# A change to a kernel

A Trainium2 kernel in Tile for eight cores. Each change is traced through the code before it is run; then its result is given, and at the end why.

## The inputs

From the reference program:

~~~python
kernel_name = 'mk_xattn_ffn_d1_seqx_r4_cc21e9'
~~~

The reference program's inputs, by name, type and shape, before any split over the cores:

~~~text
x: bfloat16 [32, 128, 1024]
ctx_4096: bfloat16 [32, 128, 1024]
L0_xattn_Wq: bfloat16 [128, 128]
L0_xattn_bq: bfloat16 [128]
L0_xattn_Wk: bfloat16 [128, 128]
L0_xattn_bk: bfloat16 [128]
L0_xattn_Wv: bfloat16 [128, 128]
L0_xattn_bv: bfloat16 [128]
L0_xattn_Wo: bfloat16 [128, 128]
L0_xattn_bo: bfloat16 [128]
L0_ffn_gate_w: bfloat16 [8, 1024]
L0_ffn_lora_A: bfloat16 [8, 64, 1024]
L0_ffn_lora_B: bfloat16 [8, 1024, 64]
~~~

## The kernel

This version passes the check below.

~~~python
import numpy as np
import ml_dtypes
import concourse.bass as bass
import concourse.tile as tile
from concourse import mybir
from concourse.kernels.custom_comms.operand import DstId, remote_transfer
from concourse.libnrt import (
    PhysicalAddress,
    get_dma_mask_from_physical,
    logical_to_physical_core_id,
)
BF = mybir.dt.bfloat16
F32 = mybir.dt.float32
ALU = mybir.AluOpType
ACTF = mybir.ActivationFunctionType
AX = mybir.AxisListType
NB = 4
T = 1024
EPS = 1e-5
def input_shard_spec():
    return {
        "x": (("core_a", "core_b", "hbm"), None, None),
        "ctx_4096": (("core_a", "core_b", "hbm"), None, None),
        "L0_ffn_lora_A": (None, None, ("core_a", "core_b", "hbm")),
        "L0_ffn_lora_B": (None, ("core_a", "core_b", "hbm"), None),
        "L0_ffn_gate_w": (None, ("core_a", "core_b", "hbm")),
    }
def _consts():
    p = np.arange(128)
    ident = np.eye(128, dtype=np.float32)
    i = (p % 32)[:, None]
    k = np.arange(16)[None, :]
    late = np.where((k <= i - 1) & (k >= i - 16), 0.0, -1e30)
    early = np.where(i < 16, np.where(k >= i, 0.0, -1e30), np.where(k <= i - 17, 0.0, -1e30))
    heads = (p[:, None] // 16 == p[None, :] // 16).astype(np.float32)
    padm = np.zeros((128, 2, 128), np.float32)
    padm[0, 0] = np.where((p % 8 == 0) & (p // 8 < 8), -1.0, 0.0)
    padm[0, 1] = np.where((p % 8 == 0) & (p // 8 >= 8), -1.0, 0.0)
    return np.concatenate([ident, early, late, heads, padm.reshape(128, 256)], axis=1).astype(ml_dtypes.bfloat16)
def _arm_route(arm):
    rank = arm.logical % 8
    first = logical_to_physical_core_id(arm.logical - rank, arm.node_id_4, trn_type="TRN2")
    to = PhysicalAddress.from_phys(first, node_id=arm.node_id_4)
    mask = get_dma_mask_from_physical(arm.pa.phys, first) if rank else 0
    return rank, to, mask
def kernel(tc, ins, outs):
    nc = tc.nc
    x, ctx, out = ins["x"], ins["ctx_4096"], outs[0]
    cdram = nc.inline_tensor(_consts(), name="kconsts")
    ALLC = [list(range(8))]
    ET = mybir.EngineType
    PE, SP, POOL, ACT, DVE = ET.PE, ET.SP, ET.Pool, ET.Activation, ET.DVE
    with (
        tc.sbuf_pool(name="const", bufs=1) as cp,
        tc.sbuf_pool(name="work", bufs=2) as wk,
        tc.sbuf_pool(name="small", bufs=3) as sm,
        tc.psum_pool(name="psS", bufs=2) as psS,
        tc.psum_pool(name="psT", bufs=2) as psT,
        tc.psum_pool(name="psA", bufs=1) as psA,
        tc.psum_pool(name="psB", bufs=1) as psB,
        tc.psum_pool(name="psP", bufs=1) as psP,
        tc.psum_pool(name="psF", bufs=1) as psF,
    ):
        nc.scalar.preload_act_table_set("natural_log_exp_and_others")
        def bank(pool):
            names = {id(psA): "pa", id(psB): "pb", id(psP): "pp", id(psF): "pf", id(psT): "pt", id(psS): "S"}
            return pool.tile([128, 512], F32, name=names[id(pool)])
        def bank_bf(pool):
            return bank(pool)[:].bitcast(BF).rearrange("p (i d) -> p i d", d=128)
        cst = cp.tile([128, 128 + 32 + 128 + 256], BF, name="cst")
        ident = cst[:, 0:128]
        mask = cst[:, 128:160].rearrange("p (s k) -> p s k", s=2)
        heads = cst[:, 160:288]
        padm = cst[:, 288:544].rearrange("p (n t) -> p n t", n=2)
        w_nat = cp.tile([128, 4, 128], BF, name="w_nat")
        wT = cp.tile([128, 4, 128], BF, name="wT")
        xs = [cp.tile([128, T], BF, name=f"x{b}") for b in range(NB)]
        cs = [cp.tile([128, 1152], BF, name=f"c{b}") for b in range(NB)]
        bcol = cp.tile([128, 4], BF, name="bcol")
        bvb = cp.tile([128, 128], BF, name="bvb")
        a_nat = cp.tile([128, 4, 128], BF, name="a_nat")
        b_nat = cp.tile([128, 8, 64], BF, name="b_nat")
        g_nat = cp.tile([8, 128], BF, name="g_nat")
        kbd = [cp.tile([128, 8, 1040], BF, name=f"kbd{i}") for i in range(2)]
        vbd = [cp.tile([128, 8, 3, 8, 48], BF, name=f"vbd{i}") for i in range(2)]
        qlo = [cp.tile([128, 32, 32], BF, name=f"qlo{i}") for i in range(2)]
        qhi = [cp.tile([128, 32, 32], BF, name=f"qhi{i}") for i in range(2)]
        fmine = cp.tile([128, 1032], BF, name="fmine")
        fw = cp.tile([128, 8, 1032], BF, name="fw")
        zcol = cp.tile([128, 1], F32, name="zcol")
        epsc = cp.tile([128, 1], F32, name="epsc")
        bq4 = cp.tile([128, 1], F32, name="bq4")
        bkf = cp.tile([128, 1], F32, name="bkf")
        bof = cp.tile([128, 1], F32, name="bof")
        def load_w(n, w):
            nc.sync.dma_start(out=w_nat[:, n, :], in_=ins["L0_xattn_" + w][:, :])
        def load_b(n, w):
            nc.sync.dma_start(out=bcol[:, n:n + 1], in_=ins["L0_xattn_" + w][:].rearrange("(p o) -> p o", o=1))
        def load_c(b):
            nc.sync.dma_start(out=cs[b][:, 8:1032], in_=ctx[b])
        def load_x(b):
            nc.sync.dma_start(out=xs[b][:], in_=x[b])
        def load_ffn():
            nc.sync.dma_start(out=a_nat[:], in_=ins["L0_ffn_lora_A"][:, :, :].flatten_outer_dims().rearrange("(p c) d -> p c d", c=4))
            nc.sync.dma_start(out=b_nat[:], in_=ins["L0_ffn_lora_B"][:, :, :].rearrange("e p r -> p e r"))
            nc.sync.dma_start(out=g_nat[:], in_=ins["L0_ffn_gate_w"][:, :])
        def kflat(i, h):
            return kbd[i][:, h, :].bitcast(F32)
        def vflat(i, k):
            return vbd[i][:, k].rearrange("p b c d -> p (b c d)").bitcast(F32)
        def pads(b):
            nc.vector.memset(cs[b][:, 0:8], 0.0)
            nc.vector.memset(cs[b][:, 1032:1152], 0.0)
        def transpose_w(n, pool, eng):
            p = bank_bf(pool)
            nc.tensor.transpose(p[:, 0, :], w_nat[:, n, :], ident)
            (nc.scalar.copy if eng == "act" else nc.vector.tensor_copy)(wT[:, n, :], p[:, 0, :])
        def ln_stats(st, src, hf):
            nc.vector.bn_stats(st[:, hf, :], src[:, 512 * hf:512 * (hf + 1)])
        def ln_moments(st):
            mv = sm.tile([128, 2], F32, name="mv")
            nc.vector.bn_aggr(mv[:], st[:])
            return mv
        def ln_scale(mv):
            lv = sm.tile([128, 1], F32, name="lv")
            nc.scalar.activation(lv[:], mv[:, 1:2], ACTF.Ln, bias=epsc[:, 0:1])
            rstd = sm.tile([128, 1], F32, name="rstd")
            nc.scalar.activation(rstd[:], lv[:], ACTF.Exp, scale=-0.5)
            return mv, rstd
        def ln_apply(dst, src, scale):
            mv, rstd = scale
            nc.vector.tensor_scalar(dst, src, mv[:, 0:1], rstd[:, 0:1], op0=ALU.subtract, op1=ALU.mult)
        class Batch:
            def __init__(self, b):
                self.b = b
                self.kb, self.vb, self.ql, self.qh = kbd[b % 2], vbd[b % 2], qlo[b % 2], qhi[b % 2]
                self.xt, self.ct = xs[b], cs[b]
            def ln1a(self):
                st = sm.tile([128, 2, 6], F32, name="stats")
                for hf in range(2):
                    ln_stats(st, self.xt, hf)
                self.mv1 = ln_moments(st)
            def ln1s(self):
                self.sc1 = ln_scale(self.mv1)
            def ln1b(self):
                self.xn = wk.tile([128, T], BF, name="xn")
                ln_apply(self.xn[:], self.xt[:], self.sc1)
            def perm(self):
                self.cperm = wk.tile([128, 9, 16, 8], BF, name="cperm")
                nc.gpsimd.tensor_copy(self.cperm[:], self.ct[:].rearrange("c (g b k) -> c g k b", b=8, k=16))
            def K(self, hf, pool=None):
                if hf == 0:
                    self.ks = wk.tile([128, T], BF, name="ks")
                pk = bank(pool or psP)
                nc.tensor.matmul(pk[:], wT[:, 0, :], self.ct[:, 8 + 512 * hf:8 + 512 * (hf + 1)], start=True, stop=True)
                nc.scalar.activation(self.ks[:, 512 * hf:512 * (hf + 1)], pk[:], ACTF.Identity, bias=bkf[:, 0:1])
            def kdma(self, *engs):
                for h in range(8):
                    engs[h % len(engs)].dma_start(out=self.kb[16 * h:16 * h + 16, h, 8:1032], in_=self.ks[16 * h:16 * h + 16, :])
            def V(self, gt, pool=None):
                if gt == 0:
                    self.vt = wk.tile([128, 3, 8, 16, 3], BF, name="vt")
                pv = bank(pool or psP)
                for g in range(3):
                    G = 3 * gt + g
                    edge = G in (0, 8)
                    nc.tensor.matmul(
                        pv[:, 128 * g:128 * (g + 1)],
                        self.cperm[:, G].rearrange("c k b -> c (k b)"),
                        wT[:, 1, :], start=True, stop=not edge)
                    if edge:
                        nc.tensor.matmul(pv[:, 128 * g:128 * (g + 1)], padm[:, G // 8, :], bvb[:],
                                         start=False, stop=True)
                nc.scalar.copy(
                    self.vt[:, gt, :, :, :].rearrange("p h d g -> p g (h d)"),
                    pv[:, 0:384].rearrange("p (g n) -> p g n", g=3))
            def vdma(self, eng):
                for h in range(8):
                    eng.dma_start(
                        out=self.vb[16 * h:16 * h + 16, :, :, h, :],
                        in_=self.vt[:, :, h, :, :].rearrange("p t d g -> p t (d g)"))
            def Q(self, hf, pool=None):
                if hf == 0:
                    self.qs = wk.tile([128, 32, 32], BF, name="qs")
                pq = bank(pool or psP)
                nc.tensor.matmul(pq[:], wT[:, 2, :], self.xn[:, 512 * hf:512 * (hf + 1)], start=True, stop=True)
                nc.scalar.activation(self.qs[:, 16 * hf:16 * (hf + 1), :].rearrange("p a b -> p (a b)"), pq[:],
                                     ACTF.Identity, bias=bq4[:, 0:1], scale=0.25)
            def qhalves(self, hf, eng):
                w = slice(16 * hf, 16 * (hf + 1))
                eng.tensor_copy(self.ql[:, w, 0:16], self.qs[:, w, 0:16])
                eng.tensor_copy(self.qh[:, w, 16:32], self.qs[:, w, 16:32])
            def S(self, qt):
                if qt == 0:
                    self.at = wk.tile([128, 2, T], BF, name="at")
                    self.E = {}
                    self.SS = {}
                S = self.SS[qt] = bank(psS)[:].rearrange("p (s g n) -> p s g n", s=2, g=2)
                nc.tensor.matmul(
                    S.rearrange("p s g n -> p s (g n)").rearrange("p s (m k) -> p s m k", k=16), ident,
                    mask.unsqueeze(2).broadcast_to([128, 2, 16, 16]),
                    start=True, stop=False, skip_group_check=True)
                for g in range(2):
                    for i in range(3):
                        for jj in range(4):
                            j = 8 * qt + 4 * g + jj
                            s, q_, blk = ((0, self.ql, 2 * j), (0, self.qh, 2 * j + 2), (1, self.qs, 2 * j + 1))[i]
                            nc.tensor.matmul(
                                S[32 * jj:32 * jj + 32, s, g, :].rearrange("p (h k) -> p h k", k=16),
                                q_[:, j, :], self.kb[:, :, 16 * blk:16 * blk + 16],
                                start=False, stop=False, skip_group_check=True,
                                tile_position=(0, 32 * jj))
                self.nm = sm.tile([128, 16], BF, name="nm")
                nc.vector.tensor_reduce(
                    self.nm[:], S.rearrange("p s g (h k) -> p (g h) s k", k=16), axis=AX.XY, op=ALU.max, negate=True)
            def N(self, qt):
                S = self.SS[qt]
                nc.tensor.matmul(
                    S.rearrange("p s g (h k) -> p s (g h) k", k=16), ident,
                    self.nm[:].unsqueeze(1).unsqueeze(3).broadcast_to([128, 2, 16, 16]),
                    start=False, stop=True, skip_group_check=True)
                E = self.E[qt] = wk.tile([128, 2, 2, 128], BF, name="E")
                nc.scalar.activation(E[:], S, ACTF.Exp)
            def X(self, qt):
                pt = bank_bf(psT)
                for s in range(2):
                    for g in range(2):
                        nc.tensor.transpose(pt[:, 2 * s + g, :], self.E[qt][:, s, g, :], ident)
                nc.vector.tensor_copy(
                    self.at[:, :, 256 * qt:256 * (qt + 1)].rearrange("p s (g q) -> p s g q", g=2),
                    pt[:, 0:4, :].rearrange("p (s g) q -> p s g q", s=2))
            def Z(self, hf):
                self.pz = pz = bank(psB)
                for s in range(2):
                    nc.tensor.matmul(pz[:], heads, self.at[:, s, 512 * hf:512 * (hf + 1)], start=(s == 0), stop=(s == 1))
            def A(self, hf):
                pz = self.pz
                lz = wk.tile([128, 512], F32, name="lz")
                nc.scalar.activation(lz[:], pz[:], ACTF.Ln)
                rz = wk.tile([128, 512], BF, name="rz")
                nc.scalar.activation(rz[:], lz[:], ACTF.Exp, scale=-1.0)
                pa = bank(psA)
                def av(blk, s, q0, q1, start=False, stop=False):
                    G, bb = blk // 8, blk % 8
                    nc.tensor.matmul(
                        pa[:, q0 - 512 * hf:q1 - 512 * hf],
                        self.vb[:, bb, G // 3, :, :].rearrange("p h (d g) -> p (h d) g", g=3)[:, :, G % 3],
                        self.at[:, s, q0:q1], start=start, stop=stop, skip_group_check=True)
                for jj in range(16):
                    j = 16 * hf + jj
                    av(2 * j + 1, 1, 32 * j, 32 * j + 32, start=(jj == 0))
                for jj in range(17):
                    j = 16 * hf + jj
                    lo, hi = max(32 * j - 16, 512 * hf), min(32 * j + 16, 512 * (hf + 1))
                    av(2 * j, 0, lo, hi, stop=(jj == 16))
                self.ao = wk.tile([128, 512], BF, name="ao")
                nc.vector.tensor_tensor(self.ao[:], pa[:], rz[:], op=ALU.mult)
            def O(self, hf):
                if hf == 0:
                    self.x2 = wk.tile([128, T], BF, name="x2")
                    self.st2 = sm.tile([128, 2, 6], F32, name="stats")
                po = bank(psB)
                nc.tensor.matmul(po[:], wT[:, 3, :], self.ao[:], start=True, stop=True)
                c = slice(512 * hf, 512 * (hf + 1))
                nc.vector.scalar_tensor_tensor(self.x2[:, c], po[:], bof[:, 0:1], self.xt[:, c], op0=ALU.add, op1=ALU.add)
                ln_stats(self.st2, self.x2, hf)
                if hf == 1:
                    self.mv2 = ln_moments(self.st2)
            def O1(self):
                self.sc2 = ln_scale(self.mv2)
            def O2(self):
                self.x2n = wk.tile([128, T], BF, name="x2n")
                ln_apply(self.x2n[:], self.x2[:], self.sc2)
            def FT(self):
                self.x2nT = wk.tile([128, 8, 128], BF, name="x2nT")
                pt = bank_bf(psT)
                for i in range(8):
                    nc.tensor.transpose(pt[:, i, :], self.x2n[:, 128 * i:128 * (i + 1)], ident)
                nc.scalar.copy(self.x2nT[:], pt)
            def FG(self):
                pl = bank(psF)
                for i in range(8):
                    nc.tensor.matmul(pl[:, 0:8], self.x2nT[:, i, :], fw[:, i, 1024:1032], start=(i == 0), stop=(i == 7))
                lg = sm.tile([128, 8], F32, name="lg")
                nc.vector.tensor_copy(lg[:], pl[:, 0:8])
                top = sm.tile([128, 8], F32, name="top")
                nc.vector.max(top[:], lg[:])
                nt = sm.tile([128, 1], F32, name="nt")
                nc.vector.tensor_scalar(nt[:], top[:, 0:1], -1.0, None, op0=ALU.mult)
                ex = sm.tile([128, 8], F32, name="ex")
                nc.scalar.activation(ex[:], lg[:], ACTF.Exp, bias=nt[:, 0:1])
                self.route = lg, top, ex
            def FG2(self):
                lg, top, ex = self.route
                sel = sm.tile([128, 8], F32, name="sel")
                ssum = sm.tile([128, 1], F32, name="ssum")
                nc.vector.scalar_tensor_tensor(sel[:], lg[:], top[:, 1:2], ex[:], op0=ALU.is_ge, op1=ALU.mult, accum_out=ssum[:])
                rs = sm.tile([128, 1], F32, name="rs")
                nc.vector.reciprocal(rs[:], ssum[:])
                self.wx = wk.tile([128, 8, 16], BF, name="wx")
                nc.scalar.mul(self.wx[:], sel[:].unsqueeze(2).broadcast_to([128, 8, 16]), rs[:, 0:1])
            def FH(self, part):
                if part == 0:
                    self.ph = bank(psF)
                for c in (0, 1) if part == 0 else (2, 3):
                    for i in range(8):
                        nc.tensor.matmul(self.ph[:, 128 * c:128 * (c + 1)], fw[:, i, 128 * c:128 * (c + 1)],
                                         self.x2nT[:, i, :], start=(i == 0), stop=(i == 7))
            def FW(self):
                pw = bank(psT)
                nc.tensor.matmul(pw[:, 0:128], self.wx[:].rearrange("p e r -> p (e r)"), ident, start=True, stop=True)
                self.wf = wf = wk.tile([128, 128], BF, name="wf")
                nc.scalar.copy(wf[:], pw[:, 0:128])
            def FW2(self):
                wf = self.wf
                self.hw = wk.tile([128, 4, 128], BF, name="hw")
                nc.vector.tensor_tensor(self.hw[:], self.ph[:].rearrange("p (c t) -> p c t", c=4),
                                        wf[:].unsqueeze(1).broadcast_to([128, 4, 128]), op=ALU.mult)
            def FY(self, hf, pool=None):
                py = bank(pool or psF)
                for c in range(4):
                    nc.tensor.matmul(py[:], self.hw[:, c, :], fw[:, 4 * hf:4 * hf + 4, 512 + 128 * c:640 + 128 * c],
                                     start=(c == 0), stop=(c == 3))
                c = slice(512 * hf, 512 * (hf + 1))
                nc.vector.tensor_tensor(self.xt[:, c], py[:], self.x2[:, c], op=ALU.add)
        def ffn_weights():
            pt = bank_bf(psT)
            bflat = b_nat[:].rearrange("p e r -> p (e r)").rearrange("p (q c) -> p q c", c=4)
            for c in range(4):
                nc.tensor.transpose(pt[:, c, :], a_nat[:, c, :], ident)
            for c in range(4):
                nc.tensor.transpose(pt[:, 4 + c, :], bflat[:, :, c], ident)
            nc.vector.tensor_copy(fmine[:, 0:1024], pt.rearrange("p i d -> p (i d)"))
            pt2 = bank_bf(psF)
            nc.tensor.transpose(pt2[:, 0, 0:8], g_nat[:], cst[0:8, 0:8])
            nc.vector.tensor_copy(fmine[:, 1024:1032], pt2[:, 0, 0:8])
            cc.remote_dma_broadcast_einops(fw[:], fmine[:], remote_sem=cc.sems[0], repeat="R p f -> S p R f")
            cc.wait_inc(cc.sems[0], 16, acquire=[fw[:]])
        out4 = out[:, :, :].rearrange("(r n) p f -> n r p f", n=NB)
        widths = [T] * (NB - 1) + [T // 2] * 2
        bufs = [nc.dram_tensor(f"recv{i}", [7, 128, w], BF) for i, w in enumerate(widths)]
        cols = [(b, 0, T) for b in range(NB - 1)] + [(NB - 1, 0, T // 2), (NB - 1, T // 2, T)]
        def deliver(send=(), store=()):
            for arm in tc.SwitchCoreId([POOL, SP], n=256):
                rank, to, mask = _arm_route(arm)
                if rank:
                    for i in send:
                        b, lo, hi = cols[i]
                        cc.remote_dma_fused([remote_transfer(
                            dst_ids=[DstId(rid=to.rid, pnc=to.pnc)], dma_engine_mask=mask,
                            remote_sem=cc.sems[1 + i].sem, src=xs[b][:, lo:hi], dst=bufs[i][rank - 1])])
                else:
                    for i in store:
                        b, lo, hi = cols[i]
                        nc.sync.dma_start(out=out4[b, 0][:, lo:hi], in_=xs[b][:, lo:hi])
                        cc.wait_inc(cc.sems[1 + i], 3 * 16 + 4 * 8, acquire=[bufs[i][:, :, :]])
                        nc.sync.dma_start(out=out4[b, 1:8][:, :, lo:hi], in_=bufs[i][:, :, :])
        with (
            tc.collective(replica_groups=ALLC, shared_outs=[fw[:]] + [t[:, :, :] for t in bufs],
                          sems=1 + len(bufs)) as cc,
            tc.manual_schedule(engines={PE, SP, POOL, ACT, DVE}),
        ):
            B = [Batch(b) for b in range(NB)]
            load_c(0)
            load_w(0, "Wk")
            nc.sync.dma_start(out=cst[:], in_=cdram[:, :])
            load_b(0, "bk")
            load_x(0)
            load_w(1, "Wv")
            load_w(2, "Wq")
            load_b(2, "bq")
            nc.sync.dma_start(out=bvb[:], in_=ins["L0_xattn_bv"][:].rearrange("(o f) -> o f", o=1).broadcast_to([128, 128]))
            load_c(1)
            load_w(3, "Wo")
            load_b(1, "bv")
            load_b(3, "bo")
            load_x(1)
            nc.vector.memset(zcol[:], 0.0)
            nc.vector.memset(epsc[:], EPS)
            pads(0)
            for h in range(8):
                if h % 2 == 0:
                    nc.vector.memset(kflat(0, h), 0.0)
                else:
                    nc.scalar.copy(kflat(0, h), zcol[:].broadcast_to([128, 520]))
            for h in range(7):
                nc.gpsimd.memset(vflat(0, h), 0.0)
            nc.scalar.copy(vflat(0, 7), zcol[:].broadcast_to([128, 576]))
            def zero_q(i, eng):
                eng.memset(qlo[i][:].bitcast(F32)[:, :, 8:16], 0.0)
                eng.memset(qhi[i][:].bitcast(F32)[:, :, 0:8], 0.0)
            zero_q(0, nc.vector)
            B[0].perm()
            def warm(n, pool):
                p = bank(pool)
                for _ in range(n):
                    nc.tensor.matmul(p[:], kbd[0][:, 0, 0:128], kbd[0][:, 0, 0:512], start=True, stop=True)
            warm(7, psS)
            transpose_w(0, psA, "act")
            nc.vector.tensor_copy(bkf[:], bcol[:, 0:1])
            B[0].K(0, psP)
            B[0].K(1, psB)
            B[0].kdma(nc.sync, nc.gpsimd)
            B[0].ln1a()
            transpose_w(1, psT, "dve")
            transpose_w(2, psF, "dve")
            nc.vector.tensor_scalar(bq4[:], bcol[:, 2:3], 0.25, None, op0=ALU.mult)
            B[0].ln1s()
            B[0].ln1b()
            B[0].V(0, psA)
            B[0].V(1, psP)
            B[0].V(2, psB)
            B[0].vdma(nc.gpsimd)
            B[0].Q(0, psT)
            B[0].Q(1, psF)
            for b in range(1, NB):
                pads(b)
            for h in range(2):
                nc.vector.memset(kflat(1, h), 0.0)
            for hf in range(2):
                B[0].qhalves(hf, nc.vector)
            for h in range(2, 6):
                nc.scalar.copy(kflat(1, h), zcol[:].broadcast_to([128, 520]))
            B[1].ln1a()
            load_ffn()
            for b in range(2, NB):
                load_c(b)
                load_x(b)
            warm(6, psS)
            def wo_setup():
                transpose_w(3, psF, "dve")
                pb = bank(psB)
                nc.tensor.matmul(pb[:, 0:1], wT[:, 3, :], bcol[:, 1:2], start=True, stop=True)
                nc.vector.tensor_tensor(bof[:], pb[:, 0:1], bcol[:, 3:4], op=ALU.add)
            prev = None
            def slot(b, q, x0, x1, x2):
                nonlocal prev
                for f in x0:
                    f()
                B[b].S(q)
                if prev:
                    B[prev[0]].X(prev[1])
                for f in x1:
                    f()
                B[b].N(q)
                prev = (b, q)
                for f in x2:
                    f()
            def second_kbd():
                for h in range(6, 8):
                    nc.vector.memset(kflat(1, h), 0.0)
            def second_vbd():
                for h in range(8):
                    nc.gpsimd.memset(vflat(1, h), 0.0)
            L = lambda f, *a: (lambda: f(*a))
            for b in range(NB):
                me = B[b]
                nx = B[b + 1] if b + 1 < NB else None
                n2 = B[b + 2] if b + 2 < NB else None
                p1 = B[b - 1] if b >= 1 else None
                p2 = B[b - 2] if b >= 2 else None
                x = [[[], [], []] for _ in range(4)]
                def put(q, i, *fs):
                    x[q][i] += fs
                if p2:
                    put(0, 0, p2.FW2)
                if nx:
                    put(0, 1, nx.perm)
                if b == 0:
                    put(0, 1, second_kbd, L(zero_q, 1, nc.gpsimd), second_vbd, L(nx.K, 0), nx.ln1s, nx.ln1b)
                if p2:
                    put(0, 1, L(p2.FY, 0))
                if nx:
                    put(0, 1 if b else 2, L(nx.K, 1), L(nx.kdma, nc.sync))
                if p1:
                    put(0, 1, L(p1.Z, 1))
                    put(0, 2, L(p1.A, 1))
                if nx:
                    put(1, 1, L(nx.V, 0))
                if b == 0:
                    put(1, 1, wo_setup)
                if p2:
                    put(1, 1, L(p2.FY, 1))
                if p1:
                    put(1, 1, L(p1.O, 1))
                    put(1, 2, p1.O1, p1.O2)
                if nx:
                    put(1, 2, L(nx.Q, 0), L(nx.qhalves, 0, nc.gpsimd))
                if nx:
                    put(2, 1, L(nx.V, 1))
                if p1:
                    put(2, 1, p1.FT)
                if b == 0:
                    put(2, 1, ffn_weights)
                if p2:
                    put(2, 1, L(deliver, [b - 2], []))
                if n2:
                    put(2, 1, n2.ln1a)
                put(2, 1, L(me.Z, 0))
                put(2, 2, L(me.A, 0))
                if nx:
                    put(2, 2, L(nx.Q, 1), L(nx.qhalves, 1, nc.gpsimd))
                if p1:
                    put(2, 2, p1.FG)
                if n2:
                    put(2, 2, n2.ln1s)
                if nx:
                    put(3, 1, L(nx.V, 2), L(nx.vdma, nc.sync))
                if p1:
                    put(3, 1, p1.FG2, L(p1.FH, 0))
                put(3, 1, L(me.O, 0))
                if n2:
                    put(3, 1, n2.ln1b)
                if p2:
                    put(3, 1, L(deliver, [], [b - 2]))
                if p1:
                    put(3, 2, L(p1.FH, 1), p1.FW)
                if n2:
                    put(3, 2, L(n2.K, 0))
                for q in range(4):
                    slot(b, q, *x[q])
            a, z = B[NB - 2], B[NB - 1]
            z.X(3)
            a.FW2()
            z.Z(1)
            z.A(1)
            a.FY(0)
            z.O(1)
            a.FY(1, psP)
            z.O1()
            deliver([NB - 2], [])
            deliver([], [NB - 2])
            warm(6, psS)
            z.O2()
            z.FT()
            z.FG()
            z.FH(0)
            z.FG2()
            z.FH(1)
            z.FW()
            z.FW2()
            z.FY(0, psP)
            z.FY(1, psB)
            deliver([NB - 1, NB], [NB - 1, NB])
~~~

## The check

Each version is built for the chip and then run in the instruction-level simulator with its race detector on. The run must end, and the outputs must be finite and agree with the reference within bounds. A version can fail by a data race, a semaphore race, a deadlock, NaN or inf, wrong values, a read of memory that it has not written, or a refusal by the build. The simulator fills memory that was never written with NaN and refuses most reads of bytes that still belong to an earlier tile. Tile gives a tile its slot at its first write; tiles of one tag take their slots in the order in which the code first writes them, while other ready work may be reordered; a deadlock over slots is found when the kernel is built.

## Change 1, to the kernel above

~~~diff
--- before.py
+++ after.py
@@ -148,12 +148,15 @@
             def perm(self):
                 self.cperm = wk.tile([128, 9, 16, 8], BF, name="cperm")
                 nc.gpsimd.tensor_copy(self.cperm[:], self.ct[:].rearrange("c (g b k) -> c g k b", b=8, k=16))
-            def K(self, hf, pool=None):
+            def K(self, hf, pool=None, eng="act"):
                 if hf == 0:
                     self.ks = wk.tile([128, T], BF, name="ks")
                 pk = bank(pool or psP)
                 nc.tensor.matmul(pk[:], wT[:, 0, :], self.ct[:, 8 + 512 * hf:8 + 512 * (hf + 1)], start=True, stop=True)
-                nc.scalar.activation(self.ks[:, 512 * hf:512 * (hf + 1)], pk[:], ACTF.Identity, bias=bkf[:, 0:1])
+                if eng == "act":
+                    nc.scalar.activation(self.ks[:, 512 * hf:512 * (hf + 1)], pk[:], ACTF.Identity, bias=bkf[:, 0:1])
+                else:
+                    nc.vector.tensor_scalar(self.ks[:, 512 * hf:512 * (hf + 1)], pk[:], bkf[:, 0:1], None, op0=ALU.add)
             def kdma(self, *engs):
                 for h in range(8):
                     engs[h % len(engs)].dma_start(out=self.kb[16 * h:16 * h + 16, h, 8:1032], in_=self.ks[16 * h:16 * h + 16, :])
@@ -174,9 +177,9 @@
                 nc.scalar.copy(
                     self.vt[:, gt, :, :, :].rearrange("p h d g -> p g (h d)"),
                     pv[:, 0:384].rearrange("p (g n) -> p g n", g=3))
-            def vdma(self, eng):
+            def vdma(self, *engs):
                 for h in range(8):
-                    eng.dma_start(
+                    engs[h % len(engs)].dma_start(
                         out=self.vb[16 * h:16 * h + 16, :, :, h, :],
                         in_=self.vt[:, :, h, :, :].rearrange("p t d g -> p t (d g)"))
             def Q(self, hf, pool=None):
@@ -229,43 +232,43 @@
                 nc.vector.tensor_copy(
                     self.at[:, :, 256 * qt:256 * (qt + 1)].rearrange("p s (g q) -> p s g q", g=2),
                     pt[:, 0:4, :].rearrange("p (s g) q -> p s g q", s=2))
-            def Z(self, hf):
+            def Z(self, lo, hi):
                 self.pz = pz = bank(psB)
                 for s in range(2):
-                    nc.tensor.matmul(pz[:], heads, self.at[:, s, 512 * hf:512 * (hf + 1)], start=(s == 0), stop=(s == 1))
-            def A(self, hf):
-                pz = self.pz
+                    nc.tensor.matmul(pz[:, 0:hi - lo], heads, self.at[:, s, lo:hi], start=(s == 0), stop=(s == 1))
+            def A(self, lo, hi):
+                n = hi - lo
                 lz = wk.tile([128, 512], F32, name="lz")
-                nc.scalar.activation(lz[:], pz[:], ACTF.Ln)
+                nc.scalar.activation(lz[:, 0:n], self.pz[:, 0:n], ACTF.Ln)
                 rz = wk.tile([128, 512], BF, name="rz")
-                nc.scalar.activation(rz[:], lz[:], ACTF.Exp, scale=-1.0)
+                nc.scalar.activation(rz[:, 0:n], lz[:, 0:n], ACTF.Exp, scale=-1.0)
                 pa = bank(psA)
                 def av(blk, s, q0, q1, start=False, stop=False):
                     G, bb = blk // 8, blk % 8
                     nc.tensor.matmul(
-                        pa[:, q0 - 512 * hf:q1 - 512 * hf],
+                        pa[:, q0 - lo:q1 - lo],
                         self.vb[:, bb, G // 3, :, :].rearrange("p h (d g) -> p (h d) g", g=3)[:, :, G % 3],
                         self.at[:, s, q0:q1], start=start, stop=stop, skip_group_check=True)
-                for jj in range(16):
-                    j = 16 * hf + jj
-                    av(2 * j + 1, 1, 32 * j, 32 * j + 32, start=(jj == 0))
-                for jj in range(17):
-                    j = 16 * hf + jj
-                    lo, hi = max(32 * j - 16, 512 * hf), min(32 * j + 16, 512 * (hf + 1))
-                    av(2 * j, 0, lo, hi, stop=(jj == 16))
+                for j in range(lo // 32, hi // 32):
+                    av(2 * j + 1, 1, 32 * j, 32 * j + 32, start=(j == lo // 32))
+                for j in range(lo // 32, hi // 32 + 1):
+                    av(2 * j, 0, max(32 * j - 16, lo), min(32 * j + 16, hi), stop=(j == hi // 32))
                 self.ao = wk.tile([128, 512], BF, name="ao")
-                nc.vector.tensor_tensor(self.ao[:], pa[:], rz[:], op=ALU.mult)
-            def O(self, hf):
-                if hf == 0:
+                nc.vector.tensor_tensor(self.ao[:, 0:n], pa[:, 0:n], rz[:, 0:n], op=ALU.mult)
+            def O(self, lo, hi):
+                if lo == 0:
                     self.x2 = wk.tile([128, T], BF, name="x2")
-                    self.st2 = sm.tile([128, 2, 6], F32, name="stats")
+                    self.st2 = sm.tile([128, 3, 6], F32, name="stats2")
+                    self.nst = 0
                 po = bank(psB)
-                nc.tensor.matmul(po[:], wT[:, 3, :], self.ao[:], start=True, stop=True)
-                c = slice(512 * hf, 512 * (hf + 1))
-                nc.vector.scalar_tensor_tensor(self.x2[:, c], po[:], bof[:, 0:1], self.xt[:, c], op0=ALU.add, op1=ALU.add)
-                ln_stats(self.st2, self.x2, hf)
-                if hf == 1:
-                    self.mv2 = ln_moments(self.st2)
+                nc.tensor.matmul(po[:, 0:hi - lo], wT[:, 3, :], self.ao[:, 0:hi - lo], start=True, stop=True)
+                nc.vector.scalar_tensor_tensor(self.x2[:, lo:hi], po[:, 0:hi - lo], bof[:, 0:1], self.xt[:, lo:hi],
+                                               op0=ALU.add, op1=ALU.add)
+                nc.vector.bn_stats(self.st2[:, self.nst, :], self.x2[:, lo:hi])
+                self.nst += 1
+                if hi == T:
+                    self.mv2 = sm.tile([128, 2], F32, name="mv")
+                    nc.vector.bn_aggr(self.mv2[:], self.st2[:, 0:self.nst, :])
             def O1(self):
                 self.sc2 = ln_scale(self.mv2)
             def O2(self):
@@ -278,27 +281,25 @@
                     nc.tensor.transpose(pt[:, i, :], self.x2n[:, 128 * i:128 * (i + 1)], ident)
                 nc.scalar.copy(self.x2nT[:], pt)
             def FG(self):
-                pl = bank(psF)
+                self.pl = pl = bank(psT)
                 for i in range(8):
                     nc.tensor.matmul(pl[:, 0:8], self.x2nT[:, i, :], fw[:, i, 1024:1032], start=(i == 0), stop=(i == 7))
-                lg = sm.tile([128, 8], F32, name="lg")
-                nc.vector.tensor_copy(lg[:], pl[:, 0:8])
-                top = sm.tile([128, 8], F32, name="top")
-                nc.vector.max(top[:], lg[:])
                 nt = sm.tile([128, 1], F32, name="nt")
-                nc.vector.tensor_scalar(nt[:], top[:, 0:1], -1.0, None, op0=ALU.mult)
-                ex = sm.tile([128, 8], F32, name="ex")
-                nc.scalar.activation(ex[:], lg[:], ACTF.Exp, bias=nt[:, 0:1])
-                self.route = lg, top, ex
+                nc.vector.tensor_reduce(nt[:], pl[:, 0:8], axis=AX.X, op=ALU.max, negate=True)
+                self.top = sm.tile([128, 8], F32, name="top")
+                nc.vector.max(self.top[:], pl[:, 0:8])
+                self.ex = sm.tile([128, 8], F32, name="ex")
+                nc.scalar.activation(self.ex[:], pl[:, 0:8], ACTF.Exp, bias=nt[:, 0:1])
             def FG2(self):
-                lg, top, ex = self.route
                 sel = sm.tile([128, 8], F32, name="sel")
                 ssum = sm.tile([128, 1], F32, name="ssum")
-                nc.vector.scalar_tensor_tensor(sel[:], lg[:], top[:, 1:2], ex[:], op0=ALU.is_ge, op1=ALU.mult, accum_out=ssum[:])
+                nc.vector.scalar_tensor_tensor(sel[:], self.pl[:, 0:8], self.top[:, 1:2], self.ex[:],
+                                               op0=ALU.is_ge, op1=ALU.mult, accum_out=ssum[:])
                 rs = sm.tile([128, 1], F32, name="rs")
                 nc.vector.reciprocal(rs[:], ssum[:])
                 self.wx = wk.tile([128, 8, 16], BF, name="wx")
-                nc.scalar.mul(self.wx[:], sel[:].unsqueeze(2).broadcast_to([128, 8, 16]), rs[:, 0:1])
+                nc.vector.tensor_scalar(self.wx[:], sel[:].unsqueeze(2).broadcast_to([128, 8, 16]), rs[:, 0:1], None,
+                                        op0=ALU.mult)
             def FH(self, part):
                 if part == 0:
                     self.ph = bank(psF)
@@ -337,9 +338,10 @@
             cc.remote_dma_broadcast_einops(fw[:], fmine[:], remote_sem=cc.sems[0], repeat="R p f -> S p R f")
             cc.wait_inc(cc.sems[0], 16, acquire=[fw[:]])
         out4 = out[:, :, :].rearrange("(r n) p f -> n r p f", n=NB)
-        widths = [T] * (NB - 1) + [T // 2] * 2
+        widths = [T] * (NB - 1) + [T // 4] * 4
         bufs = [nc.dram_tensor(f"recv{i}", [7, 128, w], BF) for i, w in enumerate(widths)]
-        cols = [(b, 0, T) for b in range(NB - 1)] + [(NB - 1, 0, T // 2), (NB - 1, T // 2, T)]
+        cols = [(b, 0, T) for b in range(NB - 1)] + [(NB - 1, T // 4 * i, T // 4 * (i + 1)) for i in (0, 2, 1, 3)]
+        LAST = list(range(NB - 1, NB + 3))
         def deliver(send=(), store=()):
             for arm in tc.SwitchCoreId([POOL, SP], n=256):
                 rank, to, mask = _arm_route(arm)
@@ -350,9 +352,10 @@
                             dst_ids=[DstId(rid=to.rid, pnc=to.pnc)], dma_engine_mask=mask,
                             remote_sem=cc.sems[1 + i].sem, src=xs[b][:, lo:hi], dst=bufs[i][rank - 1])])
                 else:
+                    for b in sorted({cols[i][0] for i in store}):
+                        nc.sync.dma_start(out=out4[b, 0], in_=xs[b][:])
                     for i in store:
                         b, lo, hi = cols[i]
-                        nc.sync.dma_start(out=out4[b, 0][:, lo:hi], in_=xs[b][:, lo:hi])
                         cc.wait_inc(cc.sems[1 + i], 3 * 16 + 4 * 8, acquire=[bufs[i][:, :, :]])
                         nc.sync.dma_start(out=out4[b, 1:8][:, :, lo:hi], in_=bufs[i][:, :, :])
         with (
@@ -361,9 +364,9 @@
             tc.manual_schedule(engines={PE, SP, POOL, ACT, DVE}),
         ):
             B = [Batch(b) for b in range(NB)]
-            load_c(0)
             load_w(0, "Wk")
             nc.sync.dma_start(out=cst[:], in_=cdram[:, :])
+            load_c(0)
             load_b(0, "bk")
             load_x(0)
             load_w(1, "Wv")
@@ -399,7 +402,7 @@
             transpose_w(0, psA, "act")
             nc.vector.tensor_copy(bkf[:], bcol[:, 0:1])
             B[0].K(0, psP)
-            B[0].K(1, psB)
+            B[0].K(1, psB, "dve")
             B[0].kdma(nc.sync, nc.gpsimd)
             B[0].ln1a()
             transpose_w(1, psT, "dve")
@@ -410,7 +413,8 @@
             B[0].V(0, psA)
             B[0].V(1, psP)
             B[0].V(2, psB)
-            B[0].vdma(nc.gpsimd)
+            B[0].vdma(nc.gpsimd, nc.sync)
+            B[1].perm()
             B[0].Q(0, psT)
             B[0].Q(1, psF)
             for b in range(1, NB):
@@ -453,6 +457,7 @@
                 for h in range(8):
                     nc.gpsimd.memset(vflat(1, h), 0.0)
             L = lambda f, *a: (lambda: f(*a))
+            H = T // 2
             for b in range(NB):
                 me = B[b]
                 nx = B[b + 1] if b + 1 < NB else None
@@ -464,7 +469,7 @@
                     x[q][i] += fs
                 if p2:
                     put(0, 0, p2.FW2)
-                if nx:
+                if nx and b:
                     put(0, 1, nx.perm)
                 if b == 0:
                     put(0, 1, second_kbd, L(zero_q, 1, nc.gpsimd), second_vbd, L(nx.K, 0), nx.ln1s, nx.ln1b)
@@ -473,8 +478,8 @@
                 if nx:
                     put(0, 1 if b else 2, L(nx.K, 1), L(nx.kdma, nc.sync))
                 if p1:
-                    put(0, 1, L(p1.Z, 1))
-                    put(0, 2, L(p1.A, 1))
+                    put(0, 1, L(p1.Z, H, T))
+                    put(0, 2, L(p1.A, H, T))
                 if nx:
                     put(1, 1, L(nx.V, 0))
                 if b == 0:
@@ -482,22 +487,25 @@
                 if p2:
                     put(1, 1, L(p2.FY, 1))
                 if p1:
-                    put(1, 1, L(p1.O, 1))
-                    put(1, 2, p1.O1, p1.O2)
+                    put(1, 1, L(p1.O, H, T))
                 if nx:
                     put(1, 2, L(nx.Q, 0), L(nx.qhalves, 0, nc.gpsimd))
+                if p1:
+                    put(1, 2, p1.O1)
+                if p1:
+                    put(2, 1, p1.O2)
                 if nx:
                     put(2, 1, L(nx.V, 1))
-                if p1:
-                    put(2, 1, p1.FT)
                 if b == 0:
                     put(2, 1, ffn_weights)
                 if p2:
                     put(2, 1, L(deliver, [b - 2], []))
+                put(2, 1, L(me.Z, 0, H))
                 if n2:
                     put(2, 1, n2.ln1a)
-                put(2, 1, L(me.Z, 0))
-                put(2, 2, L(me.A, 0))
+                if p1:
+                    put(2, 2, p1.FT)
+                put(2, 2, L(me.A, 0, H))
                 if nx:
                     put(2, 2, L(nx.Q, 1), L(nx.qhalves, 1, nc.gpsimd))
                 if p1:
@@ -508,37 +516,63 @@
                     put(3, 1, L(nx.V, 2), L(nx.vdma, nc.sync))
                 if p1:
                     put(3, 1, p1.FG2, L(p1.FH, 0))
-                put(3, 1, L(me.O, 0))
+                if p1 and not nx:
+                    put(3, 1, L(p1.FH, 1), p1.FW)
+                put(3, 1, L(me.O, 0, H))
                 if n2:
                     put(3, 1, n2.ln1b)
                 if p2:
                     put(3, 1, L(deliver, [], [b - 2]))
-                if p1:
-                    put(3, 2, L(p1.FH, 1), p1.FW)
-                if n2:
-                    put(3, 2, L(n2.K, 0))
+                if nx:
+                    if p1:
+                        put(3, 2, L(p1.FH, 1), p1.FW)
+                    if n2:
+                        put(3, 2, L(n2.K, 0))
+                else:
+                    put(3, 2, p1.FW2, L(me.Z, H, H + H // 2), L(p1.FY, 0), L(me.A, H, H + H // 2), L(p1.FY, 1, psP),
+                        L(deliver, [b - 1], []), L(me.O, H, H + H // 2))
                 for q in range(4):
                     slot(b, q, *x[q])
-            a, z = B[NB - 2], B[NB - 1]
+            z = B[NB - 1]
             z.X(3)
-            a.FW2()
-            z.Z(1)
-            z.A(1)
-            a.FY(0)
-            z.O(1)
-            a.FY(1, psP)
+            z.Z(H + H // 2, T)
+            z.A(H + H // 2, T)
+            z.O(H + H // 2, T)
             z.O1()
-            deliver([NB - 2], [])
             deliver([], [NB - 2])
-            warm(6, psS)
-            z.O2()
-            z.FT()
+            warm(7, psS)
+            x2n = wk.tile([128, T], BF, name="x2n")
+            z.x2nT = wk.tile([128, 8, 128], BF, name="x2nT")
+            for hf in range(2):
+                ln_apply(x2n[:, H * hf:H * (hf + 1)], z.x2[:, H * hf:H * (hf + 1)], z.sc2)
+            for hf in range(2):
+                pt = bank_bf(psT)
+                for i in range(4):
+                    c = H * hf + 128 * i
+                    nc.tensor.transpose(pt[:, i, :], x2n[:, c:c + 128], ident)
+                (nc.scalar.copy if hf == 0 else nc.vector.tensor_copy)(z.x2nT[:, 4 * hf:4 * hf + 4, :], pt[:, 0:4, :])
+            ph = bank(psF)
+            def experts(i0, i1):
+                for c in range(4):
+                    for i in range(i0, i1):
+                        nc.tensor.matmul(ph[:, 128 * c:128 * (c + 1)], fw[:, i, 128 * c:128 * (c + 1)], z.x2nT[:, i, :],
+                                         start=(c == 0 and i == 0), stop=(i == 7), skip_group_check=True)
+            py = [bank(psP), bank(psB)]
+            nc.tensor.matmul(py[1][:], ident, z.x2[:, H:T], start=True, stop=False)
+            experts(0, 4)
             z.FG()
-            z.FH(0)
+            experts(4, 8)
             z.FG2()
-            z.FH(1)
             z.FW()
-            z.FW2()
-            z.FY(0, psP)
-            z.FY(1, psB)
-            deliver([NB - 1, NB], [NB - 1, NB])
+            hw = wk.tile([128, 4, 128], BF, name="hw")
+            for c in range(4):
+                nc.vector.tensor_tensor(hw[:, c, :], ph[:, 128 * c:128 * (c + 1)], z.wf[:], op=ALU.mult)
+            for c in range(4):
+                for hf in range(2):
+                    nc.tensor.matmul(py[hf][:], hw[:, c, :], fw[:, 4 * hf:4 * hf + 4, 512 + 128 * c:640 + 128 * c],
+                                     start=(c == 0 and hf == 0), stop=(c == 3))
+            for k in range(2):
+                c = slice(256 * k, 256 * (k + 1))
+                nc.vector.tensor_tensor(z.xt[:, c], py[0][:, c], z.x2[:, c], op=ALU.add)
+                nc.scalar.copy(z.xt[:, H + 256 * k:H + 256 * (k + 1)], py[1][:, c])
+            deliver(LAST, LAST)
~~~

### Trace

1. The diff, hunk by hunk.
- `K` gains `eng`; the "dve" form uses `tensor_scalar` from PSUM `pk` into `ks`.
- `vdma` takes several queues.
- `Z`, `A`, `O` take column ranges `lo, hi`; banks `pb` and `pa`; new tag `stats2`, [128,3,6].
- `FG` puts the logits in `psT` (tag `pt`, two slots) and keeps them until `FG2`; `wx` moves to the vector engine.
- `widths`, `cols`, `LAST`: seven receive buffers, semaphores 0 to 7; the own-rank store covers a whole batch.
- `load_c(0)` moves behind two loads; `B[0].K(1, psB, "dve")`; `vdma(nc.gpsimd, nc.sync)`.
- `B[1].perm()` is called in the prologue; the loop's call becomes `if nx and b`.
- In the loop, `O2`, `FT`, `FH(1)`, `FW` move, and the last batch gets quarter ranges.
- The tail is rewritten: split transposes, `experts`, and a residual added through `ident`.

2. `K` with "dve". `tensor_scalar(ks[:, 512:1024], pk[:], bkf[:, 0:1], None, op0=ALU.add)` has one PSUM input, an F32 [128,1] scalar and a bf16 SBUF output. `bkf` is written by `tensor_copy(bkf[:], bcol[:, 0:1])` one line above the first `K`. The operands are legal.

3. Ranges in `A`. For (0, 512): odd blocks have j = 0..15, with start at j = 0; even blocks have j = 0..16, the first covering 0..16 and the last 496..512. For (512, 768): j = 16..23, then 16..24, with j = 16 giving 512..528 and j = 24 giving 752..768. For (768, 1024): j = 24..31, then 24..32; j = 32 gives 1008..1024 with blk 64, so G = 8, bb = 0, which is inside `vb`. The first matmul's start clears the written-bits of the whole bank, as the Trainium skill's PSUM page states, so the later disjoint columns overwrite and the second pass adds. Columns 0..n are all written before `pa[:, 0:n]` is read.

4. Does `Z(H, H + H // 2)` run before its columns exist? It reads `at[:, s, 512:768]`. Slot (3, 3) calls `B[prev[0]].X(prev[1])` with prev = (3, 2), which writes columns 512..768, before the x2 list runs. The last quarter follows `z.X(3)`. The order holds.

5. `O` for the last batch: `nst` runs 0, 1, 2, with widths 512, 256, 256. `bn_aggr` takes `st2[:, 0:3, :]`, all written. Whether it weights by count the Trainium skill does not say; the printed lines do not settle it.

6. `pt` slots. Within one iteration the order is `X`, `FT`, `FG`, `X` of slot 3, `FG2`, `FW`. With two slots, slot 3's `X` takes the slot of `FT`, freed by its copy; `FW` finds a slot free, as that of `pl` is freed after `FG2`, which comes earlier in the code. In iteration 3, `FW` still follows `FG2`. No cycle forms.

7. Reads of `pl`: DVE `tensor_reduce` and `max`, then an ACT `Exp`, then DVE in `FG2`. These touch one bank from two engines, but one tile, so the same-bank pair is serialised automatically. `scalar_tensor_tensor` has one PSUM tensor and one SBUF tensor.

8. `pf` has one slot. `FH` holds `ph` until `FW2`. In iteration 3 the order is `FH(0)`, `FH(1)`, `FW`, `FW2`, then `FY(0)` in `psF`. The tail's `ph` follows `FY(0)`'s read. `pb` alternates `Z`, `A`, `O` in order, and `A` reads `pz` before `O` first writes.

9. `B[1].perm()` in the prologue. Its copy is `nc.gpsimd.tensor_copy(self.cperm[:], self.ct[:].rearrange("c (g b k) -> c g k b", ...))`, so it reads all 9·16·8 = 1152 columns of `cs[1]`. Who writes them? `load_c(1)` writes `cs[b][:, 8:1032]`, that is 1024 columns. Columns 0..8 and 1032..1152 are written only by `pads(1)`. Is that before the call? The code reads: `B[0].vdma(nc.gpsimd, nc.sync)`, `B[1].perm()`, `B[0].Q(0, psT)`, `B[0].Q(1, psF)`, `for b in range(1, NB): pads(b)`. The only earlier call is `pads(0)`, which writes `cs[0]`. Previously `nx.perm` ran in slot (0, 0), after that loop.

10. Could the dependency tracking place the memsets first? Dependencies follow the traced order: the read of the pad bytes is traced before the memset, so the edge makes the memset wait for the copy. POOL and DVE are also under `manual_schedule`. Could the bytes have been written by another name? `cs[1]` is a tile of its own in the `const` pool with `bufs=1` and name `c1`; no other line writes it. The 128 pad columns are therefore unwritten on every schedule.

11. Do the bytes matter? G = 0 holds columns 0..127, including pads 0..7; G = 8 holds 1024..1151, including pads 1032..1151. `V` uses `cperm[:, G]` as the stationary operand, so the pad keys' value rows come out of NaN fill. They pass through `vt` and `vdma` into `vbd[1]`, where a zero weight times NaN is still NaN. The invalid read happens first, at the copy.

12. Remaining places. Receive: `cols` has 3 + 4 entries, `bufs` 7, `sems=1 + len(bufs)` is 8, and the highest index used is 7. Widths of 256 match the `cols` ranges. `experts` starts only at c = 0, i = 0, then adds into columns whose bits that start cleared. `py[1]` starts with the `ident` product, and the later `start=(c == 0 and hf == 0)` never restarts it. The `x2`, `hw` and `x2n` tags each keep at most two live tiles.

13. Weighing: the banks, ranges and semaphores close. The unsettled weighting in step 5 is only a doubt. The read in step 9 is certain on every schedule and is met in the prologue, before any output. The forecast is that the version fails at `B[1].perm()`, reading pad columns of `cs[1]` that were never written; the NaN downstream is the consequence.

Verdict before the run: it reads memory that it has not written, or goes out of bounds (chance of passing: 4 in 100).

### Result

The version read memory that it had not written, or went out of bounds.

~~~text
concourse.bass_interp.WorkerFailure: Worker process crashed during simulation: 1 (exit code 1), 2 (exit code 1), 3 (exit code 1), 4 (exit code 1), 5 (exit code 1), 6 (exit code 1), 7 (exit code 1), 8 (exit code 1)
Worker 1 raised RuntimeError: Attempt to read data for sbuf tensor c1_130 (id: 14) accessed memory that's partially uninitialized
(The other workers' errors are in this exception's `raised`, and on stderr.)
~~~

## Trying a fix

Step 9 already found this fault: `c1` in the message is `cs[1]`, whose 8 + 120 pad columns `B[1].perm()` reads before `pads(1)` writes them. The repair must put those writes ahead of the early call. Later `perm` calls already follow the pad loop.

~~~diff
--- before.py
+++ after.py
@@ -415,9 +415,9 @@
             B[0].V(2, psB)
             B[0].vdma(nc.gpsimd, nc.sync)
+            for b in range(1, NB):
+                pads(b)
             B[1].perm()
             B[0].Q(0, psT)
             B[0].Q(1, psF)
-            for b in range(1, NB):
-                pads(b)
             for h in range(2):
                 nc.vector.memset(kflat(1, h), 0.0)
~~~

With the loop first, both memsets and `load_c(1)` together write all 1152 columns of `cs[1]`, and the copy depends on them. The memsets need no tile that a later instruction frees, so no wait cycle or added space results. The remaining risk is a fault hidden by the early crash: the unequal widths given to `bn_aggr`, or the accumulation flags of `experts` and `py` in the tail. Their traced order looks sound, so a pass is likely. Chance of passing: 80 in 100.

The patched version passed the check.

The run confirms that the pad memsets, traced before `B[1].perm()`, close the fault, and that no second fault stops this check; it was not run on a chip. The patch cures the fault and keeps the early call. The vector engine's own order is unchanged, but the copy now waits behind `ln1b` and the earlier vector work; `pads(1)` beside `pads(0)` would also do. No run tested the other hunks alone.

## Why change 1 failed

The deciding rule is that a read takes only bytes written by instructions traced before it; a memset traced later is ordered after the read and cannot supply it. The rule on unwritten memory comes from the stated check. Before the change, the slot loop placed `nx.perm` after every `pads(b)`.

On a chip (not run) the copy would take whatever bytes lay there. `V` turns them into value rows for the pad keys. `early` leaves those of key blocks 0 and 64 unmasked for some queries, so finite stale bytes could give wrong values.

The trace in hindsight. The forecast of the failure was right. Steps 9 and 10 decided it and hold. Step 6's order holds; it leaves out `ffn_weights`, which takes a `pt` slot at `b == 0`, where no `FT` or `FG` runs. Step 11's "a zero weight times NaN" covers only part of the case: in key blocks 0 and 64, only queries that `early` masks give a pad key zero weight (`late` serves the odd blocks, which hold no pads); for the others the zero key columns score 0 before the maximum is subtracted, so the weight is not masked to zero. Step 12's "adds" is loose: where the start cleared the bits, the first matmul on a column overwrites and only the later ones add. Step 5's doubt on weighting did not decide the run: the patched version keeps the 512, 256, 256 pieces and agrees with the reference within the check's bounds.

To carry over. When a call that reads a whole tile is moved earlier, list every writer whose bytes the call needs, padding memsets as well as the load, and check that each stands before the new place in the code.
